# A change to a kernel

A Trainium2 kernel in raw Bass. Each change is traced through the code before it is run; then its result is given, and at the end why.

## The inputs

From the reference program:

~~~python
kernel_name = 'mk_adaln_d2_jaxref_r8_61f287'
~~~

The reference program's inputs, by name, type and shape:

~~~text
L0_attn_hidden_states: float32 [4, 256, 256]
L0_attn_Wz: float32 [256, 4096]
L0_attn_Wx: float32 [256, 4096]
L0_attn_WB: float32 [256, 1024]
L0_attn_WC: float32 [256, 1024]
L0_attn_Wdt: float32 [256, 64]
L0_attn_conv_w: float32 [6144, 4]
L0_attn_conv_b: float32 [6144]
L0_attn_dt_bias: float32 [64]
L0_attn_A_log: float32 [64]
L0_attn_D: float32 [64]
L0_attn_norm_w: float32 [4096]
L0_attn_Wout: float32 [4096, 256]
L0_ffn_gate_w: float32 [16, 256]
L0_ffn_w_gate: float32 [16, 256, 176]
L0_ffn_w_up: float32 [16, 256, 176]
L0_ffn_w_down: float32 [16, 176, 256]
L0_ffn_ws_gate: float32 [256, 352]
L0_ffn_ws_up: float32 [256, 352]
L0_ffn_ws_down: float32 [352, 256]
L0_c: float32 [4, 256]
L0_wmod: float32 [256, 1536]
L1_attn_Wq: float32 [256, 256]
L1_attn_Wk: float32 [256, 256]
L1_attn_Wv: float32 [256, 256]
L1_attn_Wo: float32 [256, 256]
L1_ffn_router_w: float32 [16, 256]
L1_ffn_router_bias: float32 [16]
L1_ffn_expert_gate_w: float32 [16, 128, 256]
L1_ffn_expert_up_w: float32 [16, 128, 256]
L1_ffn_expert_down_w: float32 [16, 256, 128]
L1_ffn_shared_gate_w: float32 [128, 256]
L1_ffn_shared_up_w: float32 [128, 256]
L1_ffn_shared_down_w: float32 [256, 128]
L1_c: float32 [4, 256]
L1_wmod: float32 [256, 1536]
~~~

## The kernel

This version passes the check below. Parts that the changes do not touch are left out, as marked.

~~~python
from contextlib import ExitStack
import concourse.bass as bass
from concourse import mybir
F32 = mybir.dt.float32
F32R = mybir.dt.float32r
U32 = mybir.dt.uint32
ALU = mybir.AluOpType
ACT = mybir.ActivationFunctionType
AX = mybir.AxisListType.X
P = 128
B, S, D = 4, 256, 256
NT = B * S // P
KD = D // P
# ... lines 14 to 19 left out
E0, I0, CAP, IT = 16, 176, 128, 88
IS = 352
NIS = IS // IT
E1, F1, K1 = 16, 128, 4
# ... lines 24 to 33 left out
def build(nc, A, out):
    with ExitStack() as ctx:
# ... lines 36 to 39 left out
        bank = [ctx.enter_context(nc.psum_tensor(f"bank{i}", [P, 512], F32)) for i in range(8)]
        const = sb("const", [P, C_ALL])
        ident = const[:, C_ID:C_ID + P]
        tri_gt = const[:, C_GT:C_GT + P]
        tri_le = const[:, C_LE:C_LE + P]
        ones = const[:, C_ONE:C_ONE + P]
        causal3 = const[:, C_LE:C_LE + 3 * P]
        tri_lt = const[:, C_LT:C_LT + P]
        neg_mask = const[:, C_NEG:C_NEG + P]
        iota = const[:, C_IOTA:C_IOTA + P]
# ... lines 50 to 52 left out
        hT_hi = sb("hT_hi", [P, KD, NT * P], F32R)
        hT_lo = sb("hT_lo", [P, KD, NT * P], F32R)
# ... lines 55 to 62 left out
        y_acc = sb("y_acc", [P, NT, D])
# ... lines 64 to 68 left out
            def take(*shape, parts=P):
                n = 1
                for s in shape:
                    n *= s
                assert at[0] + n <= size, at[0] + n
                v = arena[0:parts, at[0]:at[0] + n]
                at[0] += n
                if len(shape) == 1:
                    return v
                names = "abcd"[:len(shape)]
                return v.rearrange("p (" + " ".join(names) + ") -> p " + " ".join(names),
                                   **{c: s for c, s in zip(names, shape)})
# ... lines 81 to 85 left out
        norm_tr = sem("norm_tr")
        norm_hi = sem("norm_hi")
        norm_hT = sem("norm_hT")
# ... lines 89 to 108 left out
        def norm_pool(pool, n):
            pool.wait_ge(ld_ss, 16 * (n + 1))
            for t in range(NT):
                pool.wait_ge(norm_chain, n * NC + 2 * NT + 3 + t + 1)
                nc.gpsimd.tensor_tensor(h[:, t, :], h[:, t, :], mod[:, t // 2, 0:D], ALU.add).then_inc(norm_h, 1)
        def norm_dve_lo(dve, n, banks):
            for j in range(NT // 2):
                dve.wait_ge(norm_hi, n * NT // 2 + j + 1)
                cols = slice(2 * j * P, (2 * j + 2) * P)
                nc.vector.tensor_tensor(hT_lo[:, :, cols], banks[j % 2][:, :].rearrange("p (k t) -> p k t", k=KD),
                                        hT_hi[:, :, cols].bitcast(F32), ALU.subtract).then_inc(norm_hT, 1)
        def norm_act(act, n):
            act.wait_ge(norm_chain, n * NC + 2 * NT + 1)
            nc.scalar.activation(std[:, :], std[:, :], ACT.Sqrt).then_inc(norm_std, 1)
            act.wait_ge(norm_chain, n * NC + 2 * NT + 3)
            for t in range(NT):
                nc.scalar.activation(h[:, t, :], x[:, t, :], ACT.Identity, bias=nmr[:, t:t + 1],
                                     scale=rstd[:, t:t + 1]).then_inc(norm_x, 1)
        def norm_pe(pe, n, banks):
            for j in range(NT // 2):
                pe.wait_ge(norm_h, n * NT + 2 * j + 2)
                if j >= 2:
                    pe.wait_ge(norm_hT, n * NT // 2 + j - 1)
                for k in range(KD):
                    for q in range(2):
                        last = nc.tensor.transpose(banks[j % 2][:, (2 * k + q) * P:(2 * k + q + 1) * P],
                                                   h[:, 2 * j + q, k * P:(k + 1) * P], ident)
                last.then_inc(norm_tr, 1)
        def norm_act_copy(act, n, banks):
            for j in range(NT // 2):
                act.wait_ge(norm_tr, n * NT // 2 + j + 1)
                nc.scalar.copy(hT_hi[:, :, 2 * j * P:(2 * j + 2) * P],
                               banks[j % 2][:, :].rearrange("p (k t) -> p k t", k=KD)).then_inc(norm_hi, 1)
        def mm3(out, left, right, first, last):
            nc.tensor.matmul(out, left[0], right[0], start=first, stop=False)
            nc.tensor.matmul(out, left[0], right[1], start=False, stop=False)
            return nc.tensor.matmul(out, left[1], right[0], start=False, stop=last)
# ... lines 146 to 154 left out
        take = carver()
# ... lines 156 to 234 left out
        def mod_final(dve, layer):
# ... lines 236 to 254 left out
        with nc.Block() as block:
# ... lines 256 to 303 left out
            def _(pe):
# ... lines 305 to 332 left out
                for t in range(NT):
                    for k in range(KD):
                        ts = slice(t * P, (t + 1) * P)
# ... lines 336 to 347 left out
            def _(dve):
# ... lines 349 to 351 left out
                nc.vector.memset(y_acc[:, :, :], 0.0)
# ... lines 353 to 358 left out
                    norm_stats(0, t)
                mod_final(dve, 0)
                norm_dve(dve, 0)
# ... lines 362 to 368 stand in the diff
                                        bc(dt_bias.unsqueeze(1), [P, NT, HEADS]), ALU.add).then_inc(dt_chain, 1)
                dve.wait_ge(dt_chain, 1)
                nc.vector.scalar_tensor_tensor(out=tmp[1], in0=tmp[0], scalar=-1.0, in1=tmp[0],
# ... lines 372 to 374 left out
                nc.vector.tensor_scalar(tmp[3], tmp[1], 2.0, None, ALU.add).then_inc(dt_chain, 1)
# ... lines 376 to 394 left out
                nc.vector.scalar_tensor_tensor(out=dtf, in0=tmp[6], scalar=2.0, in1=tmp[2],
                                               op0=ALU.mult, op1=ALU.add).then_inc(dt_chain, 1)
# ... lines 397 to 401 left out
                nc.vector.tensor_copy(la_r[:, :, :], la[:, 0]).then_inc(dve_setup, 1)
                dve.wait_ge(dve_setup, 2)
                nc.vector.tensor_tensor(la[:, 1], la[:, 0], la_r[:, :, :].bitcast(F32), ALU.subtract).then_inc(dve_setup, 1)
# ... lines 405 to 410 stand in the diff
        q = {n: sem("m_" + n) for n in names}
        (pe_conv, act_tap, dve_chain, dve_conv, act_xc, pe_gate, act_sg, pe_g, dve_gm, pe_xt, act_xt, pool_xd,
         pool_xe, pool_r, pe_l, act_e, dve_m, pe_y, dve_y, pe_off, dve_off, dve_g, pool_g, pe_eft, act_eft, act_law, act_sq,
         pe_out, dve_out, pool_w) = (q[n] for n in names)
        P0, P1, W0, W1, TB, Y0, Y1, OB = bank
        STEPS = GROUPS * B
# ... lines 417 to 425 left out
        with nc.Block() as block:
# ... lines 427 to 435 left out
            def _(pe):
                def project(i, k_):
# ... lines 438 to 445 left out
                    tok = slice(b * S, (b + 1) * S)
# ... lines 447 to 503 left out
                for i in range(STEPS):
                    more = i + 1 < STEPS
# ... lines 506 to 553 left out
            def _(act):
# ... lines 555 to 563 left out
                def silu(i, p_):
                    act.wait_ge(dve_conv, 3 * i + p_ + 1)
                    if i >= 2 and p_ == 0:
                        act.wait_ge(pe_xt, 2 * (i - 1))
                        act.wait_ge(dve_y, XT * (i - 1))
                    nc.scalar.activation(xc[:, i % 2, 2 * p_:2 * p_ + 2, :], acc[:, p_], ACT.Silu).then_inc(act_xc, 1)
# ... lines 570 to 600 left out
                for i in range(STEPS):
                    more = i + 1 < STEPS
# ... lines 603 to 686 left out
            def _(dve):
# ... lines 688 to 733 left out
                for i in range(STEPS):
                    more = i + 1 < STEPS
# ... lines 736 to 761 left out
        take = carver()
        wg = take(2, 4, KD, I0)
        wu = take(2, 4, KD, I0)
        wd = take(2, 4, 2, D, parts=IT)
        wsg = take(KD, IS)
        wsu = take(KD, IS)
        wsd = take(NIS, D, parts=IT)
        gate_raw = take(D, parts=E0)
        back_t = take(2, 4, P)
        back = take(4, NT * P)
        sh_a = back[0:IT].rearrange("p e (a n) -> p (e a) n", a=2)[:, 0:NIS, :]
        xe_t = take(KD, 4 * P)
        silu_g = take(2, 2 * P, parts=IT)
        act_t = take(2, 2, P, parts=IT)
        oe = take(4, D)
        sh_s = take(2, 512, parts=IT)
        small = [take(NT, E0) for _ in range(9)]
# ... lines 779 to 783 left out
        slot = takeh(NT, 4, P)
        h_r = takeh(2, NT, D)
        wsg_r = takeh(2, KD, IS)
        wsu_r = takeh(2, KD, IS)
        gate_t = takeh(2, KD, E0)
# ... lines 789 to 801 stand in the diff
            for t in range(NT):
                nc.vector.max(m8[:, t, :], scores[:, t, :]).then_inc(chain, 1)
            for t in range(NT):
# ... lines 805 to 819 left out
        with nc.Block() as block:
            @block.sync
            def _(sp):
# ... lines 823 to 827 left out
                for eq in range(NQ):
# ... lines 829 to 833 left out
                    if eq >= 2:
                        sp.wait_ge(pe_dn, 4 * (eq - 1))
                    e4, r_ = slice(4 * eq, 4 * eq + 4), eq % 2
                    sp.dma_start(wg[:, r_], A["L0_ffn_w_gate"][e4].rearrange("e (k p) i -> p e k i", p=P)).then_inc(ld_wu[r_], 16)
                    sp.dma_start(wu[:, r_], A["L0_ffn_w_up"][e4].rearrange("e (k p) i -> p e k i", p=P)).then_inc(ld_wu[r_], 16)
                    sp.dma_start(wd[:, r_], A["L0_ffn_w_down"][e4].rearrange("e (j p) n -> p e j n", p=IT)).then_inc(ld_wu[r_], 16)
            @block.tensor
            def _(pe):
                pe.wait_ge(ld_gate, 16)
                for k in range(KD):
                    last = nc.tensor.transpose(bank[4][:, k * E0:(k + 1) * E0], gate_raw[:, k * P:(k + 1) * P],
# ... lines 845 to 893 stand in the diff
                        for t in range(NT):
                            pe.wait_ge(dve_p, NT * eq + t + 1)
                            for s_ in range(2):
                                last = nc.tensor.matmul(bank[k][:, :], h_r[:, s_, t, k * P:(k + 1) * P],
# ... lines 898 to 952 stand in the diff
                nc.scalar.activation(rms_std, rms_std, ACT.Sqrt).then_inc(act_ms, 1)
                act.wait_ge(ld_sh, 48)
                nc.scalar.copy(wsg_r[:, 0], wsg).then_inc(act_sh, 1)
                nc.scalar.copy(wsu_r[:, 0], wsu).then_inc(act_sh, 1)
                act.wait_ge(pe_gw, 1)
# ... lines 958 to 1015 stand in the diff
            def _(dve):
                nc.vector.tensor_reduce(rms_std, ss[:, :, :], AX, ALU.add).then_inc(dve_ms, 1)
                dve.wait_ge(dve_ms, 1)
                nc.vector.tensor_scalar(rms_std, rms_std, 1.0 / INTER, EPS, ALU.mult, ALU.add).then_inc(dve_ms, 1)
# ... lines 1020 to 1022 left out
                for t in range(NT):
                    nc.vector.scalar_tensor_tensor(out=y_acc[:, t, :], in0=y_acc[:, t, :], scalar=rms[:, t:t + 1],
# ... lines 1025 to 1028 left out
                    norm_stats(1, t)
                norm_dve(dve, 1)
                dve.wait_ge(act_gw, 1)
                nc.vector.tensor_tensor(gate_t[:, 1].rearrange("p k e -> p (k e)"), bank[4][:, 0:KD * E0],
# ... lines 1033 to 1038 stand in the diff
                dve.wait_ge(pe_lg, 1)
                nc.vector.tensor_reduce(r_mx, lg, AX, ALU.max).then_inc(dve_rt, 1)
                dve.wait_ge(dve_rt, 1)
                nc.vector.tensor_tensor(shift, lg, bc(r_mx.unsqueeze(2), [P, NT, E0]), ALU.subtract).then_inc(dve_rt, 1)
                dve.wait_ge(act_ex, 1)
                nc.vector.tensor_reduce(r_sum, ex, AX, ALU.add).then_inc(dve_rt, 1)
                dve.wait_ge(dve_rt, 3)
                nc.vector.reciprocal(r_rec, r_sum).then_inc(dve_rt, 1)
                dve.wait_ge(dve_rt, 4)
                nc.vector.tensor_tensor(prob, ex, bc(r_rec.unsqueeze(2), [P, NT, E0]), ALU.mult).then_inc(dve_rt, 1)
                dve.wait_ge(dve_rt, 5)
# ... lines 1050 to 1065 stand in the diff
                nc.vector.tensor_scalar(qtmp, pos, CAP - 1.0, 1.0, ALU.min, ALU.add).then_inc(dve_rt, 1)
                dve.wait_ge(dve_rt, n + 2)
                nc.vector.tensor_scalar(posd, posd, -1.0, None, ALU.add).then_inc(dve_rt, 1)
                nc.vector.tensor_tensor(qpos, qtmp, sel, ALU.mult).then_inc(dve_rt, 1)
# ... lines 1070 to 1092 stand in the diff
                        if n >= 2:
                            dve.wait_ge(pe_dn, n - 1)
# ... lines 1095 to 1107 stand in the diff
        wide = take(2048)
        takeh = carver(halves, HALVES)
        w_t = takeh(4, 2, KD, D)
# ... lines 1111 to 1141 left out
        g_ = {n: sem("a_" + n) for n in names}
# ... lines 1143 to 1146 left out
        with nc.Block() as block:
# ... lines 1148 to 1161 left out
            def _(pe):
# ... lines 1163 to 1183 left out
                for t in range(NT):
# ... lines 1185 to 1187 left out
                    ts = slice(t * P, (t + 1) * P)
# ... lines 1189 to 1316 left out
            def _(dve):
# ... lines 1318 to 1368 left out
                for u in range(len(units)):
# ... lines 1370 to 1376 left out
                    if units[u][2][-1] == 3:
# ... lines 1378 to 1398 left out
                        nc.vector.tensor_tensor(x[:, t, :], x[:, t, :], otmp, ALU.add).then_inc(dve_x, 1)
        take = carver()
        r_raw = take(D, parts=E1)
        bias_row = take(E1)
        assert take(1).offset % ARENA <= 8000
        takeh = carver(halves, HALVES)
        r_t = takeh(2, KD, E1)
        gu_t = takeh(2, 2, 4, F1)
# ... lines 1407 to 1422 stand in the diff
            @block.sync
            def _(sp):
                load_gate(sp, 3)
                sp.dma_start(r_raw, A["L1_ffn_router_w"]).then_inc(ld_r, 16)
                sp.dma_start(bias_row, A["L1_ffn_router_bias"].partition_broadcast(P)).then_inc(ld_r, 16)
                load_experts(sp, 0, EARLY)
                ov = out.rearrange("b (c p) d -> p (b c) d", p=P)
                for t in range(NT):
                    sp.wait_ge(dve_x1, t + 1)
                    sp.dma_start(ov[:, t, :], x[:, t, :]).then_inc(st_out, 16)
                sp.wait_ge(st_out, 16 * NT)
            @block.tensor
            def _(pe):
                pe.wait_ge(ld_r, 32)
# ... lines 1437 to 1452 stand in the diff
                    e = order[n]
                    pe.wait_ge(ld_w1, late_all if e < EARLY else early)
                    if n:
                        pe.wait_ge(dve_wg, n)
                        pe.wait_ge(act_wd, n)
                    for s_ in range(2):
                        for k in range(KD):
                            last = nc.tensor.transpose(bank[0][:, (2 * s_ + k) * P:(2 * s_ + k + 1) * P],
                                                       w1_raw[:, e, s_, k * P:(k + 1) * P], ident)
                    last.then_inc(pe_wg, 1)
# ... lines 1463 to 1465 left out
                def up(n, th):
                    u = 2 * n + th
                    pe.wait_ge(dve_wg, n + 1)
                    if u >= 2:
                        pe.wait_ge(dve_a1, u - 1)
                    if u == 1:
                        pe.wait_ge(act_sc, 1)
                    for s_, bk in ((0, bank[2 + th]), (1, bank[4 + th])):
                        for k in range(KD):
                            tok = slice(th * 512, (th + 1) * 512)
                            last = mm3(bk[:, :], (gu_t[:, n % 2, 0, 2 * s_ + k, :], gu_t[:, n % 2, 1, 2 * s_ + k, :]),
                                       (hT_hi[:, k, tok], hT_lo[:, k, tok]), k == 0, k == KD - 1)
                    last.then_inc(pe_up1, 1)
                def down(n, th):
                    u = 2 * n + th
                    pe.wait_ge(dve_a1, u + 1)
                    pe.wait_ge(act_wd, n + 1)
                    for pr in range(2):
                        v = 2 * u + pr
                        if v >= 2:
                            w = v - 2
                            pe.wait_ge(*((act_y1, w + 1) if w < 4 else (dve_y1, 2 * (w - 4) + 2)))
                        for q_ in range(2):
                            last = nc.tensor.matmul(bank[6 + pr][:, q_ * D:(q_ + 1) * D],
# ... lines 1490 to 1496 stand in the diff
                    if n + 1 < NE:
                        weights(n + 1)
                    down(n, 0)
                    if n + 1 < NE:
                        up(n + 1, 0)
                    down(n, 1)
                    if n + 1 < NE:
                        up(n + 1, 1)
            @block.gpsimd
            def _(pool):
# ... lines 1507 to 1517 stand in the diff
                    if n >= 2:
                        act.wait_ge(pe_up1, 2 * (n - 1))
                    nc.scalar.copy(gu_t[:, n % 2, 0].rearrange("p a b -> p (a b)"), bank[0][:, :]).then_inc(act_wg, 1)
                    act.wait_ge(pe_wd, n + 1)
                    if n >= 2:
                        act.wait_ge(pe_dn1, 4 * (n - 1))
                    nc.scalar.copy(dn_t[:, n % 2], bank[1][:, 0:D]).then_inc(act_wd, 1)
                weights(0)
                for n in range(NE):
                    for th in range(2):
                        u = 2 * n + th
                        act.wait_ge(pe_up1, u + 1)
                        if u >= 2:
                            act.wait_ge(dve_a1, u - 1)
                        nc.scalar.activation(s_sb[:, th], bank[2 + th][:, :], ACT.Silu).then_inc(act_s1, 1)
                        if th == 0 and n + 1 < NE:
                            weights(n + 1)
                    if n == 0:
                        for v in range(4):
                            act.wait_ge(pe_dn1, v + 1)
                            nc.scalar.copy(y_acc[:, 2 * v:2 * v + 2, :],
                                           bank[6 + v % 2][:, :].rearrange("p (a b) -> p a b", a=2)).then_inc(act_y1, 1)
            @block.vector
            def _(dve):
# ... lines 1542 to 1551 stand in the diff
                    if n >= 2:
                        dve.wait_ge(pe_up1, 2 * (n - 1))
                    nc.vector.tensor_tensor(gu_t[:, n % 2, 1].rearrange("p a b -> p (a b)"), bank[0][:, :],
                                            gu_t[:, n % 2, 0].rearrange("p a b -> p (a b)").bitcast(F32),
                                            ALU.subtract).then_inc(dve_wg, 1)
                def product(u):
                    th = u % 2
                    dve.wait_ge(act_s1, u + 1)
                    if u >= 2:
                        dve.wait_ge(pe_dn1, 2 * (u - 1))
                    nc.vector.tensor_tensor(a_sb[:, th], bank[4 + th][:, :], s_sb[:, th], ALU.mult).then_inc(dve_a1, 1)
                def sums(u):
                    n, th = u // 2, u % 2
# ... lines 1565 to 1641 left out
def kernel(**inputs):
# ... lines 1643 to 1653 left out
    aps["const"] = nc.dram_tensor("const_in", arrays["const_in"].shape, F32, kind="ExternalInput").ap()
# ... lines 1655 to 1659 left out
~~~

## The check

Each version is built for the chip and then run in the instruction-level simulator with its race detector on. The run must end, and the outputs must be finite and agree with the reference within bounds. A version can fail by a data race, a semaphore race, a deadlock, NaN or inf, wrong values, a read of memory that it has not written, or a refusal by the build. The simulator fills memory that was never written with NaN and refuses most reads of bytes that still belong to an earlier tile. The race detector takes semaphore waits and drains, with what follows from them, as order. Queue order serves between TensorE's matmuls and transposes, except in the row-tile case below; on another engine it does not order a compute instruction's write after an earlier compute instruction's read, whatever the distance. It also counts as data races, when nothing orders them, two engines on one PSUM bank and 32-partition quadrant, reads included; two matmuls from different row tiles of one tiling mode into one bank and quadrant; and two Pool instructions in which different Q7 cores both read or both write the same 16 partitions, the cores being counted from each operand's start partition. A wait on an engine's compute instruction covers its earlier compute instructions. Most reads of SBUF or PSUM bytes last written under another tensor's name are refused, padding included.

## Change 1, to the kernel above

~~~diff
--- before.py
+++ after.py
@@ -362,7 +362,6 @@
                 dve.wait_ge(act_wdt, 1)
                 nc.vector.tensor_tensor(wdt_r[:, 1], wdt, wdt_r[:, 0].bitcast(F32), ALU.subtract).then_inc(dve_wdt, 1)
                 norm_dve_lo(dve, 0, bank[0:2])
-                mod_final(dve, 1)
                 dve.wait_ge(pe_dt, 1)
                 v3 = [t_.rearrange("p (t n) -> p t n", t=NT) for t_ in tmp]
                 nc.vector.tensor_tensor(v3[0], bank[4][:, :].rearrange("p (t n) -> p t n", t=NT),
@@ -405,6 +404,7 @@
                 dve.wait_ge(act_ef, 1)
                 nc.vector.tensor_tensor(dte, ef, dt.rearrange("p (b c) n -> p b c n", c=2)[:, :, 0, :],
                                         ALU.mult).then_inc(dve_setup, 1)
+                mod_final(dve, 1)
         names = ("pe_conv act_tap dve_chain dve_conv act_xc pe_gate act_sg pe_g dve_gm pe_xt act_xt pool_xd "
                  "pool_xe pool_r pe_l act_e dve_m pe_y dve_y pe_off dve_off dve_g pool_g pe_ef act_ef act_law act_sq "
                  "pe_out dve_out pool_w").split()
@@ -789,13 +789,15 @@
         ld_wu = [sem("ld_wu_even"), sem("ld_wu_odd")]
         act_sh, pool_sh, act_h, pool_h, dve_gw = (sem(n) for n in (
             "act_sh", "pool_sh", "act_h", "pool_h", "dve_gw"))
+        lg_t = back_t.rearrange("p r e c -> p (r e c)")[0:E0, :]
+        cum = take(NT - 1, E0)
         pool_res = sem("pool_res")
         names = ("ld_gate ld_sh dve_ms act_ms dve_res pe_gw act_gw pe_lg dve_rt act_ex dve_sel pe_pos "
-                 "dve_pos pe_sg act_sg dve_sa pe_sd act_sy dve_p dve_q pe_disp act_xe pe_q act_qt pe_up act_s dve_a "
+                 "dve_pos pe_lgt act_lgt dve_cum pe_sg act_sg dve_sa pe_sd act_sy dve_p dve_q pe_disp act_xe pe_q act_qt pe_up act_s dve_a "
                  "pe_dn act_oe pe_comb dve_y").split()
         f = {n: sem("f_" + n) for n in names}
         (ld_gate, ld_sh, dve_ms, act_ms, dve_res, pe_gw, act_gw, pe_lg, dve_rt, act_ex, dve_sel, pe_pos,
-         dve_pos, pe_sg, act_sg, dve_sa, pe_sd, act_sy, dve_p, dve_q, pe_disp, act_xe, pe_q, act_qt, pe_up, act_s,
+         dve_pos, pe_lgt, act_lgt, dve_cum, pe_sg, act_sg, dve_sa, pe_sd, act_sy, dve_p, dve_q, pe_disp, act_xe, pe_q, act_qt, pe_up, act_s,
          dve_a, pe_dn, act_oe, pe_comb, dve_y) = (f[n] for n in names)
         NQ = E0 // 4
         def topk_select(dve, scores, k, chain, n0, eq, sel, m8, i8, i8f):
@@ -845,49 +847,56 @@
                                                ident[0:E0, 0:E0])
                 last.then_inc(pe_gw, 1)
                 norm_pe(pe, 1, bank[0:2])
+                pe.wait_ge(pool_sh, 2)
+                def shared_up(u):
+                    th, j = u // NIS, u % NIS
+                    pe.wait_ge(norm_hT, NT // 2 + (NT // 4) * (th + 1))
+                    if u >= 2:
+                        pe.wait_ge(dve_sa, u - 1)
+                    tok, ij = slice(th * 512, (th + 1) * 512), slice(j * IT, (j + 1) * IT)
+                    for w, bk in ((wsg_r, bank[u % 2]), (wsu_r, bank[2 + u % 2])):
+                        for k in range(KD):
+                            last = mm3(bk[0:IT, :], (w[:, 0, k, ij], w[:, 1, k, ij]),
+                                       (hT_hi[:, k, tok], hT_lo[:, k, tok]), k == 0, k == KD - 1)
+                    last.then_inc(pe_sg, 1)
+                def shared_down(u):
+                    pe.wait_ge(dve_sa, NIS * (u // 4 + 1))
+                    if u >= 2:
+                        pe.wait_ge(act_sy, u - 1)
+                    for j in range(NIS):
+                        last = nc.tensor.matmul(bank[6 + u % 2][:, 0:D], sh_a[:, j, u % 4 * P:(u % 4 + 1) * P], wsd[:, j, :],
+                                                start=j == 0, stop=j == NIS - 1)
+                    last.then_inc(pe_sd, 1)
+                for u in range(NIS):
+                    shared_up(u)
                 pe.wait_ge(dve_gw, 1)
                 pe.wait_ge(norm_hT, 2 * NT // 2)
+                for th in range(2):
+                    tok = slice(th * 512, (th + 1) * 512)
+                    for k in range(KD):
+                        last = mm3(bank[4 + th][0:E0, :], (gate_t[:, 0, k, :], gate_t[:, 1, k, :]),
+                                   (hT_hi[:, k, tok], hT_lo[:, k, tok]), k == 0, k == KD - 1)
+                    last.then_inc(pe_lgt, 1)
+                shared_down(0)
+                shared_down(1)
+                pe.wait_ge(act_lgt, 2)
                 for t in range(NT):
-                    for k in range(KD):
-                        ts = slice(t * P, (t + 1) * P)
-                        last = mm3(bank[5][:, t * E0:(t + 1) * E0], (hT_hi[:, k, ts], hT_lo[:, k, ts]),
-                                   (gate_t[:, 0, k, :], gate_t[:, 1, k, :]), k == 0, k == KD - 1)
+                    last = nc.tensor.transpose(bank[5][:, t * E0:(t + 1) * E0], lg_t[:, t * P:(t + 1) * P],
+                                               ident[0:E0, 0:E0])
                 last.then_inc(pe_lg, 1)
-                pe.wait_ge(pool_sh, 2)
-                pe.wait_ge(ld_sh, 48)
-                for th in range(2):
-                    for j in range(NIS):
-                        u = NIS * th + j
-                        if u >= 2:
-                            pe.wait_ge(dve_sa, u - 1)
-                        tok, ij = slice(th * 512, (th + 1) * 512), slice(j * IT, (j + 1) * IT)
-                        for w, bk in ((wsg_r, bank[u % 2]), (wsu_r, bank[2 + u % 2])):
-                            for k in range(KD):
-                                last = mm3(bk[0:IT, :], (w[:, 0, k, ij], w[:, 1, k, ij]),
-                                           (hT_hi[:, k, tok], hT_lo[:, k, tok]), k == 0, k == KD - 1)
-                        last.then_inc(pe_sg, 1)
-                    for t in range(4):
-                        u = 4 * th + t
-                        pe.wait_ge(dve_sa, NIS * (th + 1))
-                        if u >= 2:
-                            pe.wait_ge(act_sy, u - 1)
-                        for j in range(NIS):
-                            last = nc.tensor.matmul(bank[6 + u % 2][:, 0:D], sh_a[:, j, t * P:(t + 1) * P], wsd[:, j, :],
-                                                    start=j == 0, stop=j == NIS - 1)
-                        last.then_inc(pe_sd, 1)
-                pe.wait_ge(dve_sel, 1)
+                shared_down(2)
+                shared_down(3)
+                shared_up(3)
+                shared_up(4)
+                pe.wait_ge(dve_sel, 2)
                 sel = small[4]
-                for t in range(NT):
-                    for s_ in range(t):
-                        nc.tensor.matmul(bank[5][:, P + t * E0:P + (t + 1) * E0], ones, sel[:, s_, :],
-                                         start=s_ == 0, stop=False)
-                    last = nc.tensor.matmul(bank[5][:, P + t * E0:P + (t + 1) * E0], tri_lt, sel[:, t, :],
-                                            start=t == 0, stop=True)
-                last.then_inc(pe_pos, 1)
-                pe.wait_ge(dve_sa, 2 * NIS)
-                pe.wait_ge(act_sy, 2 * 4)
-                pe.wait_ge(pool_h, 1)
-                for eq in range(NQ):
+                pos = bank[5][:, P:2 * P]
+                nc.tensor.matmul(pos, tri_lt, sel.rearrange("p t e -> p (t e)"), start=True, stop=False)
+                nc.tensor.matmul(pos[:, E0:], ones, cum.rearrange("p t e -> p (t e)"), start=False, stop=True).then_inc(pe_pos, 1)
+                shared_up(5)
+                for u in range(4, 8):
+                    shared_down(u)
+                def dispatch(eq):
                     for k in range(KD):
                         if eq:
                             pe.wait_ge(act_xe, 2 * eq)
@@ -898,55 +907,69 @@
                                                         slot[:, t].rearrange("p e c -> p (e c)"),
                                                         start=t + s_ == 0, stop=t == NT - 1 and s_ == 1)
                         last.then_inc(pe_disp, 1)
-                    for t in range(NT):
-                        u = NT * eq + t
-                        pe.wait_ge(dve_q, u + 1)
-                        if t >= 2:
-                            pe.wait_ge(act_qt, u - 1)
-                        elif eq:
-                            pe.wait_ge(dve_y, NT * eq - 1 + t)
-                        for e in range(4):
-                            last = nc.tensor.transpose(bank[2 + t % 2][:, e * P:(e + 1) * P], back_t[:, t % 2, e, :], ident)
-                        last.then_inc(pe_q, 1)
-                    def up(e):
-                        n = 4 * eq + e
-                        pe.wait_ge(act_xe, 2 * (eq + 1))
-                        pe.wait_ge(ld_wu[eq % 2], 48 * (eq // 2 + 1))
-                        if n >= 2:
-                            pe.wait_ge(dve_a, n - 1)
-                        if n == 1:
-                            pe.wait_ge(dve_pos, 1)
-                        for w, o in ((wg, 0), (wu, 2)):
-                            for j in range(2):
-                                for k in range(KD):
-                                    last = nc.tensor.matmul(bank[4 + n % 2][0:IT, (o + j) * P:(o + j + 1) * P],
-                                                            w[:, eq % 2, e, k, j * IT:(j + 1) * IT],
-                                                            xe_t[:, k, e * P:(e + 1) * P], start=k == 0, stop=k == KD - 1)
-                        last.then_inc(pe_up, 1)
-                    def down(e):
-                        n = 4 * eq + e
-                        pe.wait_ge(dve_a, n + 1)
-                        if n >= 2:
-                            pe.wait_ge(act_oe, n - 1)
+                def turn_back(u):
+                    pe.wait_ge(dve_q, u + 1)
+                    if u >= 2:
+                        pe.wait_ge(act_qt, u - 1)
+                    for e in range(4):
+                        last = nc.tensor.transpose(bank[2 + u % 2][:, e * P:(e + 1) * P], back_t[:, u % 2, e, :], ident)
+                    last.then_inc(pe_q, 1)
+                def up(n):
+                    eq, e = n // 4, n % 4
+                    pe.wait_ge(act_xe, 2 * (eq + 1))
+                    pe.wait_ge(ld_wu[eq % 2], 48 * (eq // 2 + 1))
+                    if n >= 2:
+                        pe.wait_ge(dve_a, n - 1)
+                    if n == 1:
+                        pe.wait_ge(dve_pos, 1)
+                    for w, o in ((wg, 0), (wu, 2)):
                         for j in range(2):
-                            last = nc.tensor.matmul(bank[6 + n % 2][:, 0:D], act_t[:, n % 2, j, :], wd[:, eq % 2, e, j, :],
-                                                    start=j == 0, stop=j == 1)
-                        last.then_inc(pe_dn, 1)
-                    up(0)
+                            for k in range(KD):
+                                last = nc.tensor.matmul(bank[4 + n % 2][0:IT, (o + j) * P:(o + j + 1) * P],
+                                                        w[:, eq % 2, e, k, j * IT:(j + 1) * IT],
+                                                        xe_t[:, k, e * P:(e + 1) * P], start=k == 0, stop=k == KD - 1)
+                    last.then_inc(pe_up, 1)
+                def down(n):
+                    eq, e = n // 4, n % 4
+                    pe.wait_ge(dve_a, n + 1)
+                    if e >= 2:
+                        pe.wait_ge(act_oe, n - 1)
+                    elif eq:
+                        pe.wait_ge(dve_y, NT * eq - 1 + e)
+                    for j in range(2):
+                        last = nc.tensor.matmul(bank[6 + n % 2][:, 0:D], act_t[:, n % 2, j, :], wd[:, eq % 2, e, j, :],
+                                                start=j == 0, stop=j == 1)
+                    last.then_inc(pe_dn, 1)
+                def combine(u):
+                    eq, t = u // NT, u % NT
+                    pe.wait_ge(act_oe, 4 * (eq + 1))
+                    pe.wait_ge(act_qt, u + 1)
+                    if t >= 2:
+                        pe.wait_ge(dve_y, u - 1)
                     for e in range(4):
-                        if e < 3:
-                            up(e + 1)
-                        down(e)
-                    for t in range(NT):
-                        u = NT * eq + t
-                        pe.wait_ge(act_oe, 4 * (eq + 1))
-                        pe.wait_ge(act_qt, NT * (eq + 1))
-                        if t >= 2:
-                            pe.wait_ge(dve_y, u - 1)
-                        for e in range(4):
-                            last = nc.tensor.matmul(bank[2 + t % 2][:, 0:D], back[:, e, t * P:(t + 1) * P], oe[:, e, :],
-                                                    start=e == 0, stop=e == 3)
-                        last.then_inc(pe_comb, 1)
+                        last = nc.tensor.matmul(bank[6 + t % 2][:, 0:D], back[:, e, t * P:(t + 1) * P], oe[:, e, :],
+                                                start=e == 0, stop=e == 3)
+                    last.then_inc(pe_comb, 1)
+                pe.wait_ge(dve_sa, 2 * NIS)
+                pe.wait_ge(act_sy, 2 * 4)
+                pe.wait_ge(pool_h, 1)
+                dispatch(0)
+                for u in range(NT):
+                    turn_back(u)
+                up(0)
+                for eq in range(NQ):
+                    for n in range(4 * eq, 4 * eq + 4):
+                        if n % 4 < 3:
+                            up(n + 1)
+                        down(n)
+                    if eq + 1 < NQ:
+                        dispatch(eq + 1)
+                    for u in range(NT * eq, NT * (eq + 1)):
+                        combine(u)
+                        if eq + 1 < NQ:
+                            turn_back(u + NT)
+                    if eq + 1 < NQ:
+                        up(4 * eq + 4)
             @block.scalar
             def _(act):
                 act.wait_ge(dve_ms, 2)
@@ -958,58 +981,74 @@
                 nc.scalar.copy(gate_t[:, 0].rearrange("p k e -> p (k e)"), bank[4][:, 0:KD * E0]).then_inc(act_gw, 1)
                 norm_act(act, 1)
                 norm_act_copy(act, 1, bank[0:2])
+                def shared_silu(u):
+                    act.wait_ge(pe_sg, u + 1)
+                    if u >= 2:
+                        act.wait_ge(dve_sa, u - 1)
+                    nc.scalar.activation(sh_s[:, u % 2], bank[u % 2][0:IT, :], ACT.Silu).then_inc(act_sg, 1)
+                def shared_y(u):
+                    act.wait_ge(pe_sd, u + 1)
+                    nc.scalar.copy(y_acc[:, u, :], bank[6 + u % 2][:, 0:D]).then_inc(act_sy, 1)
+                for u in range(NIS):
+                    shared_silu(u)
+                for th in range(2):
+                    act.wait_ge(pe_lgt, th + 1)
+                    nc.scalar.copy(lg_t[:, th * 512:(th + 1) * 512], bank[4 + th][0:E0, :]).then_inc(act_lgt, 1)
+                for u in range(4):
+                    shared_y(u)
                 act.wait_ge(dve_rt, 2)
                 nc.scalar.activation(small[1], small[0], ACT.Exp).then_inc(act_ex, 1)
+                for u in range(NIS, 2 * NIS):
+                    shared_silu(u)
                 nc.scalar.copy(h_r[:, 0], h[:, :, :]).then_inc(act_h, 1)
-                for th in range(2):
-                    for j in range(NIS):
-                        u = NIS * th + j
-                        act.wait_ge(pe_sg, u + 1)
-                        if u >= 2:
-                            act.wait_ge(dve_sa, u - 1)
-                        nc.scalar.activation(sh_s[:, u % 2], bank[u % 2][0:IT, :], ACT.Silu).then_inc(act_sg, 1)
-                    for t in range(4):
-                        u = 4 * th + t
-                        act.wait_ge(pe_sd, u + 1)
-                        nc.scalar.copy(y_acc[:, u, :], bank[6 + u % 2][:, 0:D]).then_inc(act_sy, 1)
-                for eq in range(NQ):
+                for u in range(4, 8):
+                    shared_y(u)
+                def slots_in(eq):
                     for k in range(KD):
                         act.wait_ge(pe_disp, 2 * eq + k + 1)
                         if eq:
                             act.wait_ge(pe_up, 4 * eq)
                         nc.scalar.copy(xe_t[:, k], bank[k][:, :]).then_inc(act_xe, 1)
-                    for t in range(NT):
-                        u = NT * eq + t
-                        act.wait_ge(pe_q, u + 1)
-                        if eq:
-                            act.wait_ge(pe_comb, NT * eq)
-                        else:
-                            act.wait_ge(pe_sd, 2 * 4)
-                        nc.scalar.copy(back[:, :, t * P:(t + 1) * P],
-                                       bank[2 + t % 2][:, :].rearrange("p (e c) -> p e c", e=4)).then_inc(act_qt, 1)
-                    def silu(e):
-                        n = 4 * eq + e
-                        act.wait_ge(pe_up, n + 1)
-                        if n >= 2:
-                            act.wait_ge(dve_a, n - 1)
-                        nc.scalar.activation(silu_g[:, n % 2], bank[4 + n % 2][0:IT, 0:2 * P], ACT.Silu).then_inc(act_s, 1)
-                    silu(0)
+                def back_copy(u):
+                    t = u % NT
+                    act.wait_ge(pe_q, u + 1)
+                    if u >= NT:
+                        act.wait_ge(pe_comb, u - NT + 1)
+                    else:
+                        act.wait_ge(pe_sd, 2 * 4)
+                    nc.scalar.copy(back[:, :, t * P:(t + 1) * P],
+                                   bank[2 + t % 2][:, :].rearrange("p (e c) -> p e c", e=4)).then_inc(act_qt, 1)
+                def silu(n):
+                    act.wait_ge(pe_up, n + 1)
+                    if n >= 2:
+                        act.wait_ge(dve_a, n - 1)
+                    nc.scalar.activation(silu_g[:, n % 2], bank[4 + n % 2][0:IT, 0:2 * P], ACT.Silu).then_inc(act_s, 1)
+                slots_in(0)
+                for u in range(NT):
+                    back_copy(u)
+                silu(0)
+                for eq in range(NQ):
                     for e in range(4):
                         if e < 3:
-                            silu(e + 1)
+                            silu(4 * eq + e + 1)
                         act.wait_ge(pe_dn, 4 * eq + e + 1)
                         if eq:
                             act.wait_ge(pe_comb, NT * eq)
                         nc.scalar.copy(oe[:, e, :], bank[6 + e % 2][:, 0:D]).then_inc(act_oe, 1)
+                    if eq + 1 < NQ:
+                        slots_in(eq + 1)
+                        for u in range(NT * (eq + 1), NT * (eq + 2)):
+                            back_copy(u)
+                        silu(4 * eq + 4)
             @block.gpsimd
             def _(pool):
                 for t in range(NT):
                     pool.wait_ge(dve_res, t + 1)
                     nc.gpsimd.tensor_tensor(x[:, t, :], x[:, t, :], y_acc[:, t, :], ALU.add).then_inc(pool_res, 1)
-                norm_pool(pool, 1)
                 for i_, (w, wr) in enumerate(((wsg, wsg_r), (wsu, wsu_r))):
                     pool.wait_ge(act_sh, i_ + 1)
                     nc.gpsimd.tensor_tensor(wr[:, 1], w, wr[:, 0].bitcast(F32), ALU.subtract).then_inc(pool_sh, 1)
+                norm_pool(pool, 1)
                 pool.wait_ge(act_h, 1)
                 nc.gpsimd.tensor_tensor(h_r[:, 1], h[:, :, :], h_r[:, 0].bitcast(F32), ALU.subtract).then_inc(pool_h, 1)
             @block.vector
@@ -1033,6 +1072,14 @@
                                         gate_t[:, 0].rearrange("p k e -> p (k e)").bitcast(F32),
                                         ALU.subtract).then_inc(dve_gw, 1)
                 norm_dve_lo(dve, 1, bank[0:2])
+                def shared(u):
+                    dve.wait_ge(act_sg, u + 1)
+                    if u >= NIS:
+                        dve.wait_ge(pe_sd, 4)
+                    nc.vector.tensor_tensor(sh_a[:, u % NIS, :], bank[2 + u % 2][0:IT, :], sh_s[:, u % 2],
+                                            ALU.mult).then_inc(dve_sa, 1)
+                for u in range(NIS):
+                    shared(u)
                 lg = bank[5][:, 0:P].rearrange("p (t e) -> p t e", t=NT)
                 pos = bank[5][:, P:2 * P].rearrange("p (t e) -> p t e", t=NT)
                 shift, ex, prob, eqv, sel, wt, posd, qpos, qtmp = small
@@ -1050,16 +1097,13 @@
                 n = topk_select(dve, prob, 2, dve_rt, 5, eqv, sel, m8, i8, i8f)
                 dve.wait_ge(dve_rt, n)
                 nc.vector.tensor_tensor(wt, prob, sel, ALU.mult).then_inc(dve_sel, 1)
-                def shared(th):
-                    for j in range(NIS):
-                        u = NIS * th + j
-                        dve.wait_ge(act_sg, u + 1)
-                        if th:
-                            dve.wait_ge(pe_sd, 4)
-                        nc.vector.tensor_tensor(sh_a[:, j, :], bank[2 + u % 2][0:IT, :], sh_s[:, u % 2],
-                                                ALU.mult).then_inc(dve_sa, 1)
-                shared(0)
-                shared(1)
+                nc.vector.tensor_copy(cum[:, 0, :], sel[:, 0, :]).then_inc(dve_cum, 1)
+                for t in range(1, NT - 1):
+                    dve.wait_ge(dve_cum, t)
+                    nc.vector.tensor_tensor(cum[:, t, :], cum[:, t - 1, :], sel[:, t, :],
+                                            ALU.add).then_inc(dve_cum if t < NT - 2 else dve_sel, 1)
+                for u in range(NIS, 2 * NIS):
+                    shared(u)
                 dve.wait_ge(pe_pos, 1)
                 nc.vector.scalar_tensor_tensor(out=posd, in0=pos, scalar=1.0, in1=sel, op0=ALU.add,
                                                op1=ALU.mult).then_inc(dve_rt, 1)
@@ -1070,23 +1114,29 @@
                 dve.wait_ge(dve_rt, n + 4)
                 nc.vector.tensor_scalar(qpos, qpos, -1.0, None, ALU.add).then_inc(dve_pos, 1)
                 dve.wait_ge(dve_pos, 1)
-                for eq in range(NQ):
+                def slots(eq, t):
                     if eq:
                         dve.wait_ge(pe_disp, 2 * eq)
-                    for t in range(NT):
-                        for e in range(4):
-                            last = nc.vector.tensor_scalar(slot[:, t, e, :], iota, posd[:, t, 4 * eq + e:4 * eq + e + 1],
-                                                           None, ALU.is_equal)
-                        last.then_inc(dve_p, 1)
-                    for t in range(NT):
-                        u = NT * eq + t
-                        if u >= 2:
-                            dve.wait_ge(pe_q, u - 1)
-                        for e in range(4):
-                            last = nc.vector.tensor_scalar(back_t[:, t % 2, e, :], iota,
-                                                           qpos[:, t, 4 * eq + e:4 * eq + e + 1],
-                                                           wt[:, t, 4 * eq + e:4 * eq + e + 1], ALU.is_equal, ALU.mult)
-                        last.then_inc(dve_q, 1)
+                    for e in range(4):
+                        last = nc.vector.tensor_scalar(slot[:, t, e, :], iota, posd[:, t, 4 * eq + e:4 * eq + e + 1],
+                                                       None, ALU.is_equal)
+                    last.then_inc(dve_p, 1)
+                def slots_back(u):
+                    eq, t = u // NT, u % NT
+                    if u >= 2:
+                        dve.wait_ge(pe_q, u - 1)
+                    for e in range(4):
+                        last = nc.vector.tensor_scalar(back_t[:, t % 2, e, :], iota,
+                                                       qpos[:, t, 4 * eq + e:4 * eq + e + 1],
+                                                       wt[:, t, 4 * eq + e:4 * eq + e + 1], ALU.is_equal, ALU.mult)
+                    last.then_inc(dve_q, 1)
+                for t in range(NT):
+                    slots(0, t)
+                for t in range(NT):
+                    slots_back(t)
+                dve.wait_ge(act_sy, 2 * 4)
+                for eq in range(NQ):
+                    more = eq + 1 < NQ
                     for e in range(4):
                         n = 4 * eq + e
                         dve.wait_ge(act_s, n + 1)
@@ -1095,13 +1145,19 @@
                         nc.vector.tensor_tensor(act_t[:, n % 2].rearrange("p j c -> p (j c)"),
                                                 bank[4 + n % 2][0:IT, 2 * P:4 * P], silu_g[:, n % 2],
                                                 ALU.mult).then_inc(dve_a, 1)
-                    dve.wait_ge(act_sy, 2 * 4)
+                        if more:
+                            slots(eq + 1, 2 * e)
+                            slots(eq + 1, 2 * e + 1)
+                    if more:
+                        slots_back(NT * (eq + 1))
                     for t in range(NT):
                         u = NT * eq + t
+                        if more and t + 1 < NT:
+                            slots_back(u + NT + 1)
                         dve.wait_ge(pe_comb, u + 1)
                         if eq:
                             dve.wait_ge(dve_y, u - NT + 1)
-                        nc.vector.tensor_tensor(y_acc[:, t, :], bank[2 + t % 2][:, 0:D], y_acc[:, t, :],
+                        nc.vector.tensor_tensor(y_acc[:, t, :], bank[6 + t % 2][:, 0:D], y_acc[:, t, :],
                                                 ALU.add).then_inc(dve_y, 1)
         take = carver()
         w_raw = take(4, 2, D)
@@ -1407,16 +1463,17 @@
         dn_t = take(2, D)
         s_sb = take(2, 512)
         a_sb = take(2, 512)
+        lg1_t = s_sb.rearrange("p a b -> p (a b)")[0:E1, :]
         sc1, ch1, eq1, sel1, w1, comb = (take(NT, E1) for _ in range(6))
         s1, rc1 = take(NT), take(NT)
         m8 = take(NT, 8)
         i8 = take(NT, 8).bitcast(U32)
         i8f = take(NT, 8)
-        names = ("ld_r pe_rt act_rt pe_lg act_sc dve_rt dve_comb pe_wg act_wg pe_wd act_wd pe_up act_s dve_a pe_dn "
-                 "out_a out_d dve_fin dve_x ld_out dve_r dve_wg").split()
+        names = ("ld_r act_sc dve_rt dve_comb pe_wg act_wg pe_wd act_wd pe_up act_s dve_a pe_dn "
+                 "out_a out_d dve_fin dve_x ld_out dve_wg").split()
         g_ = {n: sem("e_" + n) for n in names}
-        (ld_r, pe_rt, act_rt, pe_lg1, act_sc, dve_rt1, dve_comb1, pe_wg, act_wg, pe_wd, act_wd, pe_up1, act_s1, dve_a1,
-         pe_dn1, act_y1, dve_y1, dve_fin, dve_x1, st_out, dve_r, dve_wg) = (g_[n] for n in names)
+        (ld_r, act_sc, dve_rt1, dve_comb1, pe_wg, act_wg, pe_wd, act_wd, pe_up1, act_s1, dve_a1,
+         pe_dn1, act_y1, dve_y1, dve_fin, dve_x1, st_out, dve_wg) = (g_[n] for n in names)
         order = [E1] + list(range(EARLY, E1)) + list(range(EARLY))
         NE = len(order)
         with nc.Block() as block:
@@ -1437,16 +1494,22 @@
                 for k in range(KD):
                     last = nc.tensor.transpose(bank[4][:, k * E1:(k + 1) * E1], r_raw[:, k * P:(k + 1) * P],
                                                ident[0:E1, 0:E1])
-                last.then_inc(pe_rt, 1)
-                norm_pe(pe, 3, bank[0:2])
-                pe.wait_ge(dve_r, 1)
-                pe.wait_ge(norm_hT, 4 * NT // 2)
-                for t in range(NT):
-                    for k in range(KD):
-                        ts = slice(t * P, (t + 1) * P)
-                        last = mm3(bank[5][:, t * E1:(t + 1) * E1], (hT_hi[:, k, ts], hT_lo[:, k, ts]),
-                                   (r_t[:, 0, k, :], r_t[:, 1, k, :]), k == 0, k == KD - 1)
-                last.then_inc(pe_lg1, 1)
+                last.then_inc(pe_gw, 1)
+                pe.wait_ge(dve_gw, 2)
+                def logits():
+                    for th in range(2):
+                        pe.wait_ge(norm_hT, 3 * NT // 2 + (NT // 4) * (th + 1))
+                        tok = slice(th * 512, (th + 1) * 512)
+                        for k in range(KD):
+                            last = mm3(bank[6 + th][0:E1, :], (r_t[:, 0, k, :], r_t[:, 1, k, :]),
+                                       (hT_hi[:, k, tok], hT_lo[:, k, tok]), k == 0, k == KD - 1)
+                        last.then_inc(pe_lgt, 1)
+                def turn_logits():
+                    pe.wait_ge(act_lgt, 4)
+                    for t in range(NT):
+                        last = nc.tensor.transpose(bank[5][:, t * E1:(t + 1) * E1], lg1_t[:, t * P:(t + 1) * P],
+                                                   ident[0:E1, 0:E1])
+                    last.then_inc(pe_lg, 1)
                 early = 16 * (3 + 2 + E1 - EARLY)
                 late_all = early + 16 * (2 + EARLY)
                 def weights(n):
@@ -1490,7 +1553,10 @@
                                                     a_sb[:, th, (2 * pr + q_) * P:(2 * pr + q_ + 1) * P], dn_t[:, n % 2, :],
                                                     start=True, stop=True)
                         last.then_inc(pe_dn1, 1)
+                norm_pe(pe, 3, bank[0:2])
+                logits()
                 weights(0)
+                turn_logits()
                 up(0, 0)
                 up(0, 1)
                 for n in range(NE):
@@ -1507,11 +1573,14 @@
                 norm_pool(pool, 3)
             @block.scalar
             def _(act):
-                act.wait_ge(pe_rt, 1)
-                nc.scalar.copy(r_t[:, 0].rearrange("p k e -> p (k e)"), bank[4][:, 0:KD * E1]).then_inc(act_rt, 1)
+                act.wait_ge(pe_gw, 2)
+                nc.scalar.copy(r_t[:, 0].rearrange("p k e -> p (k e)"), bank[4][:, 0:KD * E1]).then_inc(act_gw, 1)
                 norm_act(act, 3)
                 norm_act_copy(act, 3, bank[0:2])
-                act.wait_ge(pe_lg1, 1)
+                for th in range(2):
+                    act.wait_ge(pe_lgt, 3 + th)
+                    nc.scalar.copy(lg1_t[:, th * 512:(th + 1) * 512], bank[6 + th][0:E1, :]).then_inc(act_lgt, 1)
+                act.wait_ge(pe_lg, 2)
                 nc.scalar.activation(sc1.rearrange("p t e -> p (t e)"), bank[5][:, 0:P], ACT.Sigmoid).then_inc(act_sc, 1)
                 def weights(n):
                     act.wait_ge(pe_wg, n + 1)
@@ -1542,10 +1611,10 @@
                 for t in range(NT):
                     norm_stats(3, t)
                 norm_dve(dve, 3)
-                dve.wait_ge(act_rt, 1)
+                dve.wait_ge(act_gw, 2)
                 nc.vector.tensor_tensor(r_t[:, 1].rearrange("p k e -> p (k e)"), bank[4][:, 0:KD * E1],
                                         r_t[:, 0].rearrange("p k e -> p (k e)").bitcast(F32),
-                                        ALU.subtract).then_inc(dve_r, 1)
+                                        ALU.subtract).then_inc(dve_gw, 1)
                 norm_dve_lo(dve, 3, bank[0:2])
                 def weights_lo(n):
                     dve.wait_ge(act_wg, n + 1)
~~~

### Trace

**Step 1. Hunks in order.**
- Hunks 1 and 2: `mod_final(dve, 1)` moves from after `norm_dve_lo(dve, 0, ...)` to the end of that vector block.
- Hunk 3: adds `lg_t` (a 16-partition view of `back_t`), `cum` (7x16 floats) and semaphores `pe_lgt act_lgt dve_cum`.
- Hunk 4 (PE, layer 0 FFN): shared expert split into `shared_up`/`shared_down`. Logits go transposed into banks 4 and 5, then are turned into bank 5. Positions take two matmuls. Dispatch, turn-back, up, down and combine are re-interleaved; combine uses banks 6 and 7.
- Hunk 5: ACT and Pool follow; Pool does `pool_sh` before `norm_pool`.
- Hunks 6 to 9 (DVE): `shared(u)` earlier, `cum` chain, `slots`/`slots_back` interleaved, `y_acc` sum from banks 6 and 7.
- Hunk 10: last block drops `pe_rt act_rt pe_lg dve_r`, adds `lg1_t` over `s_sb`.
- Hunks 11 to 14: last block's PE, ACT and DVE reuse `pe_gw act_gw dve_gw pe_lgt act_lgt pe_lg`.

**Step 2. `mod_final` move.** Its body is left out, so its reads and any chain counts cannot be checked. It stays on the same engine in the same block.

**Step 3. Names and counts.** The `f` list and tuple both gain three names after `dve_pos`. The last list has 18 words and its tuple 18 targets. In the last block `pe_gw` 2, `act_gw` 2, `dve_gw` 2, `pe_lgt` 3 and 4, `act_lgt` 4 and `pe_lg` 2 follow the layer 0 totals 1, 1, 1, 2, 2, 1. Whether the "a_" tuple rebinds any of these is left out.

**Step 4. Start of the shared expert.** With NT = 8, `norm_hT` holds 4 after norm 0 and climbs to 8 over norm 1. `norm_pe(pe, 1, bank[0:2])` runs j = 0..3 with `banks[j % 2]`:
- j=0: bank 0, tokens 0 to 255.
- j=1: bank 1.
- j=2: waits `norm_hT` >= 4 + 2 - 1 = 5, transposes into bank 0, raises `norm_tr` to 7.
- j=3: waits `norm_hT` >= 6, transposes into bank 1, raises `norm_tr` to 8.

ACT then reads bank 0 for j=2 after `norm_tr` 7 (`nc.scalar.copy(hT_hi...)`, `norm_hi` 7). DVE reads bank 0 after that and raises `norm_hT` to 7. For j=3 the value is 8.

Next on PE: `pe.wait_ge(pool_sh, 2)`, then `shared_up(0)`. There th = 0, so `pe.wait_ge(norm_hT, NT // 2 + (NT // 4) * (th + 1))` waits for 4 + 2 = 6. That covers the operand tokens 0 to 511. Does it also cover the output bank? `bank[u % 2]` is bank 0 for u=0, and `mm3(bk[0:IT, :], ...)` writes all 512 columns of partitions 0 to 87.

Bank 0 at that moment holds the j=2 transposes, whose readers finish only at `norm_hT` 7. The wait value 6 was already met before j=3 was issued, so it adds nothing.

**Step 5. Can another wait close it?** `u >= 2` is false for u = 0 and 1, so `dve_sa` is not consulted. `pool_sh` 2 comes from the two Pool subtractions that wait `act_sh` 1 and 2. ACT raises those before `norm_act(act, 1)`, and Pool does them before `norm_pool(pool, 1)`. So `pool_sh` says nothing about the j=2 copy. `norm_h` precedes the transposes. The removed code waited `norm_hT` >= 8 before its logits, hence before any shared write; the new 8 wait stands after the loop `for u in range(NIS): shared_up(u)`.

PE queue order orders the transpose before the matmul, but not ACT's and DVE's reads before it. The matmul into bank 0 is therefore unordered with ACT's read (`norm_hi` 7) and DVE's read (`norm_hT` 7). `shared_up(1)` does the same to bank 1 against the j=3 readers. The Trainium skill's PSUM page makes an engine pair on one bank and quadrant a collision, and here the bytes are the same too, so values can be lost.

**Step 6. Shared weights.** The removed `ld_sh` 48 wait guarded `wsd`. PE's `pool_sh` 2 follows `act_sh` 2, which follows ACT's own `ld_sh` 48, so that order survives.

**Step 7. Logits and positions.** Banks 4 and 5 take logits on 16 partitions; `dve_gw` 1 closes the gate reads of bank 4. ACT copies both halves to `lg_t` and PE waits `act_lgt` 2 before turning into bank 5. `lg_t` lies in `back_t`, first overwritten by `slots_back` after `pe_pos`, which is later on PE than the turning.

The `cum` chain: the copy gives `dve_cum` 1, t=1..5 give 2 to 6, t=6 waits 6 and raises `dve_sel` to 2. PE waits 2. The first position matmul covers 128 columns with start, the second adds `cum` block t-1 to column block t, where the bits are set. The sum is the exclusive count.

**Step 8. Expert loop.** DVE `slots(1, 0)` follows `dve_a` 1 and needs `pe_disp` 2, already met. PE `dispatch(1)` needs `dve_p` 9 to 16, all issued beside the four products. `combine(0)` needs `act_oe` 4 and `act_qt` 1. `turn_back(8)` needs `dve_q` 9, issued before DVE waits `pe_comb` 1. `slots_back(10)` needs `pe_q` 9, which PE gives after `combine(0)`. ACT `back_copy(8)` needs `pe_comb` 1 and `pe_q` 9. `down(4)` waits `dve_y` 7 before bank 6 and `down(5)` waits 8 before bank 7. No cycle shows.

**Step 9. Last block.** `logits()` waits 12 + 2 and 12 + 4, but writes banks 6 and 7, away from the transposes. `weights(0)` touches bank 0 only after `norm_hT` 16. `lg1_t` is overwritten by the Silu after `pe_up1`, later on PE than `turn_logits`.

**Step 10. Space.** `cum` adds 448 bytes per partition; the arena size is left out.

**Step 11. Weighing.** The finding is steps 4 and 5: `shared_up(0)` and `shared_up(1)` overwrite norm banks 0 and 1 with a wait two short of what closes both. The missing order is structural, so a detector working from semaphore order should report it on any timing. Wrong values would be a consequence of the same fault. The forecast is a data race on PSUM bank 0 in the layer 0 FFN block.

Verdict before the run: it fails with a data race (chance of passing: 4 in 100).

### Result

The version failed with a data race.

~~~text
PsumBankConflict: PSUM bank conflict (core 0): PE WRITE(bank0) and the earlier Activation READ(bank0) both use PSUM bank 0, partitions 0-31, and nothing orders them: the earlier instruction is Activation instruction #707 and engine PE is only synchronized with Activation instructions through #706.
Prior Instruction I-11234 : ACT TensorCopy wait:S[norm_tr]>=7 out=[dt.float32r@hT_hi_set+512:[[2048, 128], [1024, 2], [1, 256]]] in=[dt.float32@bank0_set:[[512, 128], [1, 512]]]  update:S[norm_hi]++1
Current Instruction I-10198 :  PE Matmult wait:S[norm_hT]>=6 out=[dt.float32@bank0_set:[[512, 88], [1, 512]]] in=[dt.float32r@hT_hi_set:[[2048, 128], [1, 512]], dt.float32r@halves_set+8192:[[14340, 128], [1, 88]]] start_tensor_calc=True stop_tensor_calc=False tile_size=(128, 128) tile_position=(0, 0) 
~~~

## Trying a fix

Steps 4 and 5 found it: the Matmult is `shared_up(0)` waiting `norm_hT` 6, the TensorCopy is #707 waiting `norm_tr` 7. Banks 0 and 1 need 7 and 8. Separately, `NIS` is 4, yet the calls repeat 3 and omit 6 and 7, leaving `pe_sg` at 7.

~~~diff
--- before.py
+++ after.py
@@ -851,5 +851,5 @@
                 def shared_up(u):
                     th, j = u // NIS, u % NIS
-                    pe.wait_ge(norm_hT, NT // 2 + (NT // 4) * (th + 1))
+                    pe.wait_ge(norm_hT, NT // 2 + min(NT // 2, NT // 2 - 1 + u))
                     if u >= 2:
                         pe.wait_ge(dve_sa, u - 1)
@@ -887,6 +887,6 @@
                 shared_down(2)
                 shared_down(3)
-                shared_up(3)
-                shared_up(4)
+                shared_up(NIS)
+                shared_up(NIS + 1)
                 pe.wait_ge(dve_sel, 2)
                 sel = small[4]
@@ -894,5 +894,6 @@
                 nc.tensor.matmul(pos, tri_lt, sel.rearrange("p t e -> p (t e)"), start=True, stop=False)
                 nc.tensor.matmul(pos[:, E0:], ones, cum.rearrange("p t e -> p (t e)"), start=False, stop=True).then_inc(pe_pos, 1)
-                shared_up(5)
+                for u in range(NIS + 2, 2 * NIS):
+                    shared_up(u)
                 for u in range(4, 8):
                     shared_down(u)
~~~

Waits of 7 and 8 close both norm banks before the shared matmuls, and norm 1 needs nothing from those matmuls. The calls now run 0 to 7 once, so `pe_sg` reaches the 8 that `shared_silu(7)` awaits. Calls 6 and 7 need `dve_sa` 5 and 6, raised after `dve_sel` 2, hence their place after the positions. Left-out parts, chiefly `mod_final` and the attention block's names, remain the risk. Chance of passing: 84 in 100.

The patched version passed the check.

The run bears out that 7 and 8 order the matmuls after the norm's readers; the patched version was not run on a chip. It cures the race: `shared_up(0)` may still run beside the last reads of bank 1, and `shared_up(1)` waits for those too. The call list 0 to 7 came in the same run, so no run shows the stall at `pe_sg` 7 by itself; it rests on the code. The last block needs no like mend.

## Why change 1 failed

The rule that decides the case is in the Trainium skill's PSUM page: two engines that use one bank and quadrant must be kept apart in time. TensorE's queue order does not do that for readers on ACT or DVE. Before the change, `pe.wait_ge(norm_hT, 2 * NT // 2)` stood ahead of the logits and of all shared matmuls, so both norm banks were closed. By that page a chip collides too if the two accesses overlap in time.

The second fault, which no run showed, goes by a plain count: a wait for a total needs that many increments that do not themselves depend on it. The removed loops ran u = 0 to 7. The new fixed calls 3, 4 and 5 fit three blocks a half, not four. `shared_down(4)` waits for `dve_sa` 8, whose last increment needs the Silu that waits for the eighth `pe_sg`. The repeated call 3 also gives the fifth `pe_sg`, so `shared_silu(4)` may read bank 0 with nothing to order it against the matmuls of `shared_up(4)`; this too rests on the code alone.

The trace in hindsight. The forecast of a data race was right, and steps 4 and 5 decided it. The message confirms the bank 0 pair with ACT; the DVE read and bank 1 follow from the code.

Step 1 is false in "Hunks 11 to 14": the diff has 15 hunks. The PE changes of the layer 0 FFN are two, so ACT and Pool form hunk 6, DVE hunks 7 to 10, and the last block hunks 11 to 15.

Step 5 has the order right in both versions, but its words "removed" and "new" are loose: `pe.wait_ge(norm_hT, 2 * NT // 2)` is one unchanged line, and the first four `shared_up` calls moved ahead of it.

The trace did not count the `shared_up` calls. Step 8 looked for a cycle in the expert loop only, while the code would stall before it, at `shared_down(4)`.

Steps 2, 3 and 10 left doubts to left-out lines. The failing run settles that of step 10: the version was built, so the assert in `take` held with `cum` added. The pass of the patched version shows that the `mod_final` move and the reused names of steps 2 and 3 do no harm under the check.

To carry over. When matmuls move ahead of a wait, or a wait is relaxed to the part of the operand they read, check that the smaller value, or another wait, also covers the last accesses by other engines to the PSUM banks they write. When a loop is split into single calls, count them against the totals that other engines wait for.
